# Decoder layer: causal attention plus grouped top-six mixture of experts

A Trainium2 kernel in raw Bass, and a series of changes to it. Each change is traced through the code, then its result is given.

The kernel normalizes 2048 tokens in eight groups of two tiles, transposes them into `xnT`, projects queries, keys, values and router logits for four batches, and stores the normalized rows in `rows_d`. For each batch, `max_units` computes causal row maxima and `attend` computes the attention, while routing pieces (group choice, top six, ranks, slot tables) are recorded between its steps. The expert phase then gathers rows per slot, runs each expert and scatter-adds into two accumulators, which are summed into `out`. Each engine has a `Stream` that records instructions in order; every signalled one adds one to that engine's semaphore and returns a count as a token, and `free`, `row_out` and `tok` hold the tokens that later users list. The Trainium skill's page "PSUM — Partial Sum Buffer" states that the vector, scalar and pool queues are strict FIFO, so the count of a compute instruction's token also covers the compute instructions recorded earlier on that engine, but not the DMAs, which have semaphores of their own.

## The inputs

The reference program's inputs, by name, type and shape:

~~~text
L0_attn_q_input: float32 [4, 512, 256]
L0_attn_Wq: float32 [256, 256]
L0_attn_bq: float32 [256]
L0_attn_Wk: float32 [16, 256]
L0_attn_bk: float32 [16]
L0_attn_Wv: float32 [16, 256]
L0_attn_bv: float32 [16]
L0_attn_Wo: float32 [256, 256]
L0_attn_bo: float32 [256]
L0_ffn_w_router: float32 [256, 32]
L0_ffn_corr_bias: float32 [32]
L0_ffn_gate_w: float32 [32, 256, 176]
L0_ffn_up_w: float32 [32, 256, 176]
L0_ffn_down_w: float32 [32, 176, 256]
L0_ffn_sh_gate_w: float32 [256, 352]
L0_ffn_sh_up_w: float32 [256, 352]
L0_ffn_sh_down_w: float32 [352, 256]
~~~

## The kernel

This version passes the check below. Parts that the changes do not touch are left out, as marked.

~~~python
from contextlib import ExitStack
import numpy as np
import concourse.bass as bass
from concourse import mybir
F32 = mybir.dt.float32
BF16 = mybir.dt.bfloat16
F16 = mybir.dt.float16
U32 = mybir.dt.uint32
I32 = mybir.dt.int32
ALU = mybir.AluOpType
ACT = mybir.ActivationFunctionType
AX = mybir.AxisListType.X
P = 128
B, T, D = 4, 512, 256
NTOK = B * T
NT = NTOK // P
IT = T // P
KC = D // P
NH, HD = 16, 16
E, M = 32, 176
MC = M // 2
G, GE = 8, 4
TOPK, TOPG = 6, 4
EARLY = 3
MID = EARLY + 4
PIECES = 6
K0 = 64
VRK = K0 + HD
LAST = 3
NPB = 3
NHB, NOB = 5, 9
WCOL = KC * 2 * M + 2 * D
GU = KC * 2 * M
NSLOT = (NTOK * TOPK) // P + E - 1
ROW = D + E
HUGE = 3e38
BIG = 1e30
EPS = 1e-5
SCALE = 0.25
ST_GROUP = 4
class Stream:
    def __init__(self, sem):
        self.sem, self.count, self.ops, self.seen = sem, 0, [], {}
    def __call__(self, op, after=(), signal=True):
        waits = []
        for token in after:
# ... lines 47 to 49 left out
            if self.seen.get(id(sem), 0) < value:
                self.seen[id(sem)] = value
                waits.append((sem, value))
        if signal:
            self.count += 1
        self.ops.append((waits, op, (self.sem, 1) if signal else None))
        return (self.sem, self.count) if signal else None
    def dma(self, op, sem, after=()):
        self(op, after, signal=False)
        sem[1] += 16
        self.ops[-1] = (self.ops[-1][0], op, (sem[0], 16))
        return (sem[0], sem[1])
    def wait(self, after):
        self(None, after, signal=False)
    def play(self, eng):
        for waits, op, inc in self.ops:
            for sem, value in waits:
                eng.wait_ge(sem, value)
            if op is not None:
                ins = op(eng)
                if inc:
                    ins.then_inc(*inc)
def build(nc, x, first, proj, tables, iota, shared, sdn, wts, out):
    ctx = ExitStack()
    with ctx:
        def sb(name, shape, dt=F32):
            return ctx.enter_context(nc.sbuf_tensor(name, shape, dt))
        def dsem(name):
            return [ctx.enter_context(nc.semaphore(name)), 0]
# ... lines 79 to 95 left out
        def parted(whole, shapes):
            at, views = 0, []
            for shape in shapes:
                n = int(np.prod(shape))
                v = whole[:, at:at + n]
                views.append(v.rearrange("p (a b) -> p a b", b=shape[-1]) if len(shape) > 1 else v)
                at += n
            assert at == whole.shape[1]
            return views
# ... lines 105 to 155 left out
        NOH = IT * TOPK
# ... lines 157 to 169 left out
        NXN = 8
# ... lines 171 to 182 left out
        def slot_view(n):
            v = xflat[:, slot_at[0]:slot_at[0] + n]
            slot_at[0] += n
            return v
        NXG = 8
# ... lines 188 to 192 left out
        NY = 6
        ys = [attT[:, 0, D * i:D * i + D] for i in range(NY)]
        assert slot_at[0] <= KC * NTOK
        bank = ctx.enter_context(nc.psum_tensor("bank", [P, 8, 512], F32))
        rows_d = nc.dram_tensor("rows_d", [NTOK, ROW], F32).ap()
        q_d = nc.dram_tensor("q_d", [B, 3, D, T], BF16).ap()
        k_d = nc.dram_tensor("k_d", [B, 3, HD, T], BF16).ap()
        acc_d = [nc.dram_tensor(f"acc_d{i}", [NTOK + P, D], F32).ap() for i in range(2)]
        sems = {n: ctx.enter_context(nc.semaphore(n)) for n in ("pe_s", "act_s", "dve_s", "pool_s", "sp_s")}
        pe, act, dve, pool, sp = (Stream(sems[n]) for n in ("pe_s", "act_s", "dve_s", "pool_s", "sp_s"))
        x_v = x.rearrange("(t p) d -> p t d", p=P)
        x_in = [None] * (NT // 2)
        for n, (t0, t1) in enumerate(((0, 2), (2, 4), (4, 8), (8, 12), (12, 16))):
            landed = sp.dma(lambda e, t0=t0, t1=t1: e.dma_start(xin[:, t0:t1, :], x_v[:, t0:t1, :]), dsem(f"x_s{n}"))
            x_in[t0 // 2:t1 // 2] = [landed] * ((t1 - t0) // 2)
        first_in, proj_in, tables_in, iota_in, shared_in, sdn_in = [
            act.dma(lambda e, d=dst, s=src: e.dma_start(d, s), dsem(f"const_s{n}"))
            for n, (dst, src) in enumerate(((first_sb[:, :], first), (proj_sb, proj), (tables_sb, tables),
                                            (iota_sb, iota), (shared_sb[:, :], shared), (sdn_sb[:, :, :], sdn)))]
        power = pool(lambda e: e.memset(var, -0.5))
        vones = pool(lambda e: e.memset(v_sb, 1.0))
        kones = [dve(lambda e, i=i: e.memset(ks[i][96:128, :], 1.0)) for i in range(2)]
        huge = [pool(lambda e, v=v: e.memset(v, HUGE)) for v in (sfc, masked, gsum)][-1]
        zero = dve(lambda e: e.memset(zero_sb, 0.0))
        free = [None] * 8
        xnT_ready, xn_read, row_out = [], [None] * NXN, [None] * 4
        row_s = [dsem(f"row_s{i}") for i in range(4)]
        rstd_ready = [None] * (NT // 2)
        def statistics(g):
            for t in (2 * g, 2 * g + 1):
                st = dve(lambda e, t=t: e.bn_stats(stats[:, t, :], xin[:, t, :]), [x_in[g]])
                ag = dve(lambda e, t=t: e.bn_aggr(mv[:, t, :], stats[:, t, :]), [st])
            ve = pool(lambda e: e.tensor_scalar(rstd[:, 2 * g:2 * g + 2], mv[:, 2 * g:2 * g + 2, 1], EPS, None,
                                                ALU.add), [ag])
            rstd_ready[g] = pool(lambda e: e.tensor_tensor(rstd[:, 2 * g:2 * g + 2], rstd[:, 2 * g:2 * g + 2],
                                                           var[:, 2 * g:2 * g + 2], ALU.pow), [ve, power])
        def normalize(g):
            for t in (2 * g, 2 * g + 1):
                s = t % NXN
                nm = dve(lambda e, t=t, s=s: e.tensor_scalar(xn[:, s, :], xin[:, t, :], mv[:, t, 0:1],
                                                             rstd[:, t:t + 1], ALU.subtract, ALU.mult),
                         [rstd_ready[g], xn_read[s], row_out[g % 4]])
                b = t % 4
                for k in range(KC):
                    tr = pe(lambda e, s=s, k=k, b=b: e.transpose(bank[:, b, k * P:(k + 1) * P],
                                                                 xn[:, s, k * P:(k + 1) * P], id_sb),
                            [nm, first_in, free[b]], signal=(k == KC - 1))
                xn_read[s] = tr
                free[b] = act(lambda e, t=t, b=b: e.copy(
                    xnT[:, :, t * P:(t + 1) * P],
                    bank[:, b, 0:D].rearrange("p (a b) -> p a b", a=KC)), [tr])
                xnT_ready.append(free[b])
            s = 2 * g % NXN
            row_out[g % 4] = act.dma(lambda e: e.dma_start(
                rows_d[2 * g * P:(2 * g + 2) * P, 0:D].rearrange("(t p) d -> p t d", p=P),
                xn[:, s:s + 2, :]), row_s[g % 4], [nm])
        init_s = dsem("init_s")
        w_s = dsem("w_early_s")
        qk_s = [dsem(f"qk_s{i}") for i in range(NPB)]
        stk_s = [dsem(f"stk_s{i}") for i in range(4)]
        stacked = [None] * B
        parts_free, q32_free = [None] * NPB, [None] * NPB
        QP, KP = (0, 0, 1, 1, 0, 2), (0, 1, 0, 1, 2, 0)
        st_read = [None] * B
        wrote_qk = [[] for _ in range(B)]
        proj_unit = [0]
        vr_ready, vr_read = [None] * B, [None, None]
        def project_steps(b, c, q):
            rows, r0 = (P, 0) if c < KC else (HD, K0)
            for k in range(KC):
                w = wq_sb[:, k, c * P:(c + 1) * P] if c < KC else wvrk_sb[:, k, :]
                mm = pe(lambda e, w=w, k=k: e.matmul(
                    bank[0:r0 + rows, q, :], w, xnT[:, k, b * T:(b + 1) * T], start=(k == 0), stop=(k == KC - 1)),
                    [xnT_ready[4 * b + 3], proj_in, free[q]], signal=(k == KC - 1))
            yield
            i = proj_unit[0] % NPB
            subtract = dve if b == 0 or c == KC else pool
            proj_unit[0] += 1
            bias = bq_sb[:, c:c + 1] if c < KC else bk_sb[r0:r0 + rows, 0:1]
            q3, parts3 = q32[r0:r0 + rows, i, :], parts_sb[r0:r0 + rows, i]
            free[q] = q1 = dve(lambda e: e.tensor_scalar(
                q3, bank[r0:r0 + rows, q, :], bias, SCALE if c < KC else 1.0, ALU.add, ALU.mult),
                [mm, proj_in, q32_free[i]])
            if c == KC:
                vr_ready[b] = free[q] = act(lambda e: e.copy(vr_sb[0:HD + E, b % 2, :], bank[0:HD + E, q, :]),
                                            [q1, vr_read[b % 2]])
            h1 = act(lambda e: e.copy(parts3[:, 0, :], q3), [q1, parts_free[i]])
            yield
            r1 = subtract(lambda e: e.tensor_tensor(q3, q3, parts3[:, 0, :], ALU.subtract), [h1])
            m1 = act(lambda e: e.copy(parts3[:, 1, :], q3), [r1])
            yield
            q32_free[i] = l1 = subtract(lambda e: e.tensor_tensor(parts3[:, 2, :], q3, parts3[:, 1, :],
                                                                  ALU.subtract), [m1])
            dst = q_d[b, :, c * P:(c + 1) * P, :] if c < KC else k_d[b]
            parts_free[i] = sp.dma(lambda e: e.dma_start(dst.rearrange("a p t -> p a t"), parts3), qk_s[i], [l1])
            wrote_qk[b].append(parts_free[i])
        def project(b, c, q):
            for _ in project_steps(b, c, q):
                pass
        def stack(b):
            for r in range(6):
                sp.dma(lambda e, r=r: e.dma_start(
                    qs[b % 2][16 * r:16 * r + 16, :, :],
                    q_d[b, QP[r]].rearrange("(d h) t -> d h t", h=NH)), stk_s[b % 4],
                    wrote_qk[b] + [st_read[b - 2] if b >= 2 else None])
                stacked[b] = sp.dma(lambda e, r=r: e.dma_start(
                    ks[b % 2][16 * r:16 * r + 16, :], k_d[b, KP[r]]), stk_s[b % 4])
        values_ready, scored = [None] * B, [None] * B
        def values_and_logits(b, vb):
            for i in range(IT):
                tr = pe(lambda e, i=i: e.transpose(
                    bank[:, vb, i * (HD + E):(i + 1) * (HD + E)], vr_sb[0:HD + E, b % 2, i * P:(i + 1) * P],
                    id_sb[0:HD + E, 0:HD + E]), [vr_ready[b], free[vb]], signal=(i == IT - 1))
            vr_read[b % 2] = tr
            ts = slice(b * IT, (b + 1) * IT)
            vr = bank[:, vb, 0:IT * (HD + E)].rearrange("p (t c) -> p t c", t=IT)
            values_ready[b] = dve(lambda e: e.tensor_tensor(
                v_sb[:, ts, 0:HD], vr[:, :, 0:HD], bv_sb.unsqueeze(1).to_broadcast([P, IT, HD]), ALU.add),
                [tr, vones])
            free[vb] = scored[b] = act(lambda e: e.activation(scores[:, ts, :], vr[:, :, HD:HD + E], ACT.Sigmoid),
                                       [tr, values_ready[b]])
        tok = {}
        grp = sfc[:, :, 0:E].rearrange("p t (g k) -> p t g k", k=GE)
        def route_groups(n):
            if n == 0:
                tok["gsum"] = dve(lambda e: e.tensor_tensor(
                    sfc[:, :, 0:E], scores, cb_sb.unsqueeze(1).to_broadcast([P, NT, E]), ALU.add), scored + [huge])
            prev = tok["gsum"]
            for a, c in (((0, 1), (0, 2)), ((0, 3), (1, 2)), ((1, 3), (2, 3)))[n]:
                dst = gsum[:, :, 0:G] if (a, c) == (0, 1) else pairs[:, 0]
                prev = dve(lambda e, a=a, c=c, d=dst: e.tensor_tensor(d, grp[:, :, :, a], grp[:, :, :, c], ALU.add),
                           [prev])
                if (a, c) != (0, 1):
                    prev = dve(lambda e: e.tensor_tensor(gsum[:, :, 0:G], gsum[:, :, 0:G], pairs[:, 0], ALU.max),
                               [prev])
            tok["gsum"] = prev
        def route_top(src, dst, key, quarter):
            ts = range(IT * quarter, IT * quarter + IT)
            for t in ts:
                m8 = dve(lambda e, t=t: e.max(top8[:, t, :], src[:, t, :]), [tok[key]])
            for t in ts:
                tok[key + "_top"] = dve(lambda e, t=t: e.match_replace(dst[:, t, :], top8[:, t, :], src[:, t, :], HUGE),
                                        [m8])
        def route_mask():
            g1 = dve(lambda e: e.tensor_scalar(gsel[:, :, 0:G], gsel[:, :, 0:G], HUGE, None, ALU.is_ge),
                     [tok["gsum_top"]])
            g2 = dve(lambda e: e.tensor_scalar(gsel[:, :, 0:G], gsel[:, :, 0:G], -1.0, BIG, ALU.add, ALU.mult), [g1])
            tok["masked"] = dve(lambda e: e.tensor_tensor(
                masked[:, :, 0:E].rearrange("p t (g k) -> p t g k", k=GE), grp,
                gsel[:, :, 0:G].unsqueeze(3).to_broadcast([P, NT, G, GE]), ALU.add), [g2])
        comb_s = dsem("comb_s")
        def route_combine():
            sl = tok["sel"] = dve(lambda e: e.tensor_scalar(sel, picked[:, :, 0:E], HUGE, None, ALU.is_ge),
                                  [tok["masked_top"]])
            tok["selb"] = dve(lambda e: e.tensor_copy(selb, sel), [sl])
            cm = dve(lambda e: e.tensor_tensor(comb, sel, scores, ALU.mult), [sl])
            tok["rows_full"] = sp.dma(lambda e: e.dma_start(
                rows_d[:, D:ROW].rearrange("(t p) e -> p t e", p=P), comb), comb_s, [cm])
        selb2 = selb.rearrange("p t e -> p (t e)")
        def route_totals():
            tot = pe(lambda e: e.matmul(bank[:, 5, :], mask_sb[:, 4, :], selb2, start=True, stop=True),
                     [tok["selb"], masks_ready, free[5]])
            tok["count"] = free[5] = dve(lambda e: e.tensor_reduce(
                cnt, bank[:, 5, :].rearrange("p (t e) -> p e t", e=E), AX, ALU.add), [tot])
        def route_ranks():
            pe(lambda e: e.matmul(bank[:, 4, :], mask_sb[:, 3, :], selb2, start=True, stop=True,
                                  skip_group_check=True), [tok["selb"], masks_ready, free[4]], signal=False)
            for t in range(NT - 1):
                n = NT - 1 - t
                rk = pe(lambda e, t=t, n=n: e.matmul(
                    bank[:, 4, (t + 1) * E:].rearrange("p (t e) -> p t e", e=E), mask_sb[:, 4, :],
                    selb[:, t, :].unsqueeze(1).to_broadcast([P, n, E]), start=False, stop=True,
                    skip_group_check=True), signal=(n == 1))
            tok["rank"] = free[4] = dve(lambda e: e.tensor_copy(
                pos, bank[:, 4, :].rearrange("p (t e) -> p t e", e=E)), [rk])
            ca = cmp_a[:, :, 0:NT]
            c2 = dve(lambda e: e.tensor_tensor(ca, cnt.unsqueeze(2).to_broadcast([P, E, NT]), jc_sb, ALU.is_gt),
                     [tok["count"], tables_in])
            tok["ntile"] = dve(lambda e: e.tensor_reduce(ntile, ca, AX, ALU.add), [c2])
        def route_offsets():
            c4 = dve(lambda e: e.tensor_tensor(cmp_a, ltri_sb, ntile.unsqueeze(1).to_broadcast([P, E, E]), ALU.mult),
                     [tok["ntile"]])
            c5 = dve(lambda e: e.tensor_reduce(offs, cmp_a, AX, ALU.add), [c4])
            c6 = tok["ends"] = dve(lambda e: e.tensor_tensor(ends, offs, ntile, ALU.add), [c5])
            tok["offs"] = dve(lambda e: e.tensor_scalar(offs, offs, float(P), 1.0, ALU.mult, ALU.add), [c6])
        def route_places(n):
            k6 = slice(0, TOPK)
            if n == 0:
                p1 = dve(lambda e: e.tensor_tensor(pos, pos, offs.unsqueeze(1).to_broadcast([P, NT, E]), ALU.add),
                         [tok["rank"], tok["offs"]])
                tok["places"] = dve(lambda e: e.tensor_tensor(pos, pos, sel, ALU.mult), [p1])
            elif n < 5:
                for t in range(IT * (n - 1), IT * n):
                    tok["tops"] = dve(lambda e, t=t: e.max(pos8[:, t, :], pos[:, t, :]), [tok["places"]])
            else:
                p4 = dve(lambda e: e.tensor_scalar(posu[:, :, k6], pos8[:, :, k6], -1.0, None, ALU.add),
                         [tok["tops"]])
                p5 = dve(lambda e: e.tensor_scalar(hiu[:, :, k6], posu[:, :, k6], 7, None,
                                                   ALU.logical_shift_right), [p4])
                p6 = dve(lambda e: e.tensor_scalar(lou[:, :, k6], posu[:, :, k6], P - 1, None, ALU.bitwise_and), [p4])
                dve(lambda e: e.tensor_copy(hi[:, :, k6], hiu[:, :, k6]), [p5])
                tok["places"] = dve(lambda e: e.tensor_copy(lo[:, :, k6], lou[:, :, k6]), [p6])
        def route_slot_experts():
            e1 = dve(lambda e: e.tensor_scalar(ecmp, ends, col_sb[:, 0:1], None, ALU.is_le), [tok["ends"]])
            e2 = dve(lambda e: e.tensor_reduce(ecol[:, 0:1], ecmp, AX, ALU.add), [e1])
            tok["slot_experts"] = dve(lambda e: e.tensor_scalar(ecol[:, 1:2], ecol[:, 0:1], float(E - 1), None,
                                                                ALU.min), [e2])
        def route_experts():
            e4 = pe(lambda e: e.matmul(bank[0:1, 5, 0:P], ecol[:, 1:2], id_sb, start=True, stop=True),
                    [tok["slot_experts"], free[5]])
            tok["experts"] = free[5] = dve(lambda e: e.tensor_copy(erow[:, :], bank[0:1, 5, 0:P]), [e4])
        oh_read = [None]
        def token_numbers():
            for t in range(NT):
                tok["numbers"] = dve(lambda e, t=t: e.tensor_scalar(
                    tokid[:, t:t + 1], col_sb[:, 0:1], float(t * P + 1), None, ALU.add), [first_in])
        def one_hots(b, rows):
            for q in rows:
                t, k = b * IT + q // TOPK, q % TOPK
                eng, key = (dve, "dve_marks") if b > 0 and q % 3 else (pool, "pool_marks")
                tok[key] = eng(lambda e, q=q, t=t, k=k: e.tensor_scalar(
                    oh[:, q, 0, :], iota_sb, hi[:, t, k:k + 1], tokid[:, t:t + 1], ALU.is_equal, ALU.mult),
                    [tok["numbers"], tok["places"], oh_read[0], iota_in])
            tok["row_marks"] = dve(lambda e: e.tensor_tensor(
                oh[:, rows.start:rows.stop, 1, :], iota_sb.unsqueeze(1).to_broadcast([P, len(rows), P]),
                lo[:, t, k - len(rows) + 1:k + 1].unsqueeze(2).to_broadcast([P, len(rows), P]), ALU.is_equal),
                [tok["places"], oh_read[0], iota_in])
        def table_part(b):
            for q in range(NOH):
                mm = pe(lambda e, q=q: e.matmul(bank[:, 7, 0:P], oh[:, q, 1, :], oh[:, q, 0, :],
                                                start=(q == 0), stop=(q == NOH - 1)),
                        [tok["pool_marks"], tok.get("dve_marks"), tok["row_marks"], free[7]], signal=(q == NOH - 1))
            oh_read[0] = mm
            if b == 0:
                free[7] = dve(lambda e: e.tensor_copy(table, bank[:, 7, 0:P]), [mm])
            else:
                free[7] = dve(lambda e: e.tensor_tensor(table, bank[:, 7, 0:P], table, ALU.add), [mm, tok["table"]])
            tok["table"] = free[7]
        S_BANKS, O_BANK, X_BANK = (4, 5), 6, 7
        unit = [0]
        red = [None] * B
        def max_units(b):
            pair = 2 if b == 0 else 1
            units = []
            for i in range(IT):
                nh = (4, 2, 1, 1)[i]
                for h0 in range(0, NH, nh * pair):
                    units.append((i, h0, nh))
            def run(i, h0, nh):
                b0 = 2 * (unit[0] % 3) if b == 0 else S_BANKS[unit[0] % 2]
                unit[0] += 1
                w = (i + 1) * P
                for k in range(pair):
                    for h in range(nh):
                        pe(lambda e, h=h, k=k: e.matmul(
                            bank[:, b0 + k, h * w:(h + 1) * w],
                            qs[b % 2][0:96, h0 + k * nh + h, i * P:(i + 1) * P], ks[b % 2][0:96, 0:w],
                            start=True, stop=True, skip_group_check=True),
                            [stacked[b], free[b0 + k]], signal=False)
                        mm = pe(lambda e, h=h, k=k: e.matmul(
                            bank[:, b0 + k, (h + 1) * w - P:(h + 1) * w], mask_sb[:, 0, :], mask_sb[:, 1, :],
                            start=False, stop=True, skip_group_check=True), [masks_ready],
                            signal=(k == pair - 1 and h == nh - 1))
                red[b] = dve(lambda e: e.tensor_reduce(
                    mx[:, b % 2, h0:h0 + nh * pair, i].rearrange("p (k h) -> p k h", k=pair),
                    bank[:, b0:b0 + pair, 0:nh * w].rearrange("p k (h s) -> p k h s", h=nh), AX, ALU.max),
                    [mm, max_read[b % 2]])
                for k in range(pair):
                    free[b0 + k] = red[b]
            return [lambda a=a: run(*a) for a in units]
        max_s = [dsem(f"max_s{i}") for i in range(2)]
        max_read, mpart_free, max_in = [None, None], [None, None], [None] * B
        def max_rows(b):
            i = b % 2
            n = NH * IT
            cl = dve(lambda e: e.tensor_scalar(mx[:, i], mx[:, i], -BIG / 10, -1.0, ALU.max, ALU.mult), [red[b]])
            tr = pe(lambda e: e.transpose(bank[0:n, X_BANK, 0:P], mx[:, i].rearrange("p h i -> p (h i)"),
                                          id_sb), [cl, free[X_BANK]])
            max_read[i] = tr
            m0 = free[X_BANK] = dve(lambda e: e.tensor_copy(mrow[0:n, 0, :], bank[0:n, X_BANK, 0:P]), [tr])
            h1 = dve(lambda e: e.tensor_copy(mpart[0:n, i, 0, :], mrow[0:n, 0, :]), [m0, mpart_free[i]])
            r1 = dve(lambda e: e.tensor_tensor(mrow[0:n, 1, :], mrow[0:n, 0, :], mpart[0:n, i, 0, :], ALU.subtract), [h1])
            m1 = dve(lambda e: e.tensor_copy(mpart[0:n, i, 1, :], mrow[0:n, 1, :]), [r1])
            l1 = dve(lambda e: e.tensor_tensor(mpart[0:n, i, 2, :], mrow[0:n, 1, :], mpart[0:n, i, 1, :], ALU.subtract), [m1])
            for j in range(3):
                mpart_free[i] = max_in[b] = sp.dma(lambda e, j=j: e.dma_start(
                    qs[i][96 + j:97 + j, :, :].rearrange("p h (i t) -> p (h i) t", t=P),
                    mpart[0:n, i, j, :]), max_s[i], [l1])
        NPX = 4
# ... lines 482 to 515 left out
            def filler():
                at[0] += 1
                upto = min(len(between), -(-len(between) * at[0] // places))
                for f in between[at[1]:upto]:
                    f()
                at[1] = max(at[1], upto)
# ... lines 522 to 553 left out
        def value(b, g, j, made):
# ... lines 555 to 567 left out
            return g, free[O_BANK]
        def heads_out(b, g, copied):
            s = g % 2
            for i in range(IT):
# ... lines 572 to 578 left out
            att_done[0] = free[X_BANK] = dve(lambda e: e.tensor_tensor(
                att[:, :, g * 64:g * 64 + 64].rearrange("p i (h c) -> p i h c", h=ST_GROUP),
                o4[:, :, :, 0:HD], lrec[:, s].unsqueeze(3).to_broadcast([P, IT, ST_GROUP, HD]), ALU.mult),
                [d2, att_free[0]])
        def pieces(*calls):
            return [lambda f=f, args=args: f(*args) for f, *args in calls]
        def table_pieces(b):
            return pieces(*[(one_hots, b, range(q, q + 3)) for q in range(0, NOH, 3)], (table_part, b))
# ... lines 587 to 590 left out
        def routing_done():
            after_routing.extend([(e.sem, e.count) for e in (pe, act, dve, pool)] + [tok["rows_full"]])
# ... lines 593 to 632 left out
        def start_accumulators():
            sp.dma(lambda e: e.dma_start(acc_d[1][0:NTOK, :], x), init_s)
            for a in range(2):
                tok["acc_init"] = sp.dma(lambda e, a=a: e.dma_start(acc_d[a][NTOK:NTOK + P, :], zero_sb),
                                         init_s, [zero])
        def early_weights():
            sp.dma(lambda e: e.dma_start(weights[:, 0:EARLY * WCOL], wts[:, 0:EARLY * WCOL]), w_s)
        def merged(a, b):
            out, j = [], 0
            for i, f in enumerate(a):
                out.append(f)
                upto = len(b) * (i + 1) // len(a)
                out += b[j:upto]
                j = upto
            return out
        statistics(0)
        for g in range(2):
            statistics(g + 1)
            normalize(g)
        units = [project_steps(0, c, (6, 7, 4)[c]) for c in (KC, 0, 1)]
        statistics(3)
        def step():
            for u in units:
                next(u, None)
        step()
        step()
        normalize(2)
        step()
        normalize(3)
        step()
        stack(0)
        masks_ready = act(lambda e: e.copy(mask_sb, masks32), [tables_in])
        statistics(4)
        for g in range(4, NT // 2):
            if g + 1 < NT // 2:
                statistics(g + 1)
            normalize(g)
        values_and_logits(0, 6)
        project(1, KC, 7)
        project(1, 0, 6)
        others = pieces((project, 1, 1, 7), (values_and_logits, 1, 7), (stack, 1), (project, 2, KC, 6),
                        (project, 2, 0, 7))
        for f in merged(max_units(0), others):
            f()
        max_rows(0)
        project(2, 1, 6)
        values_and_logits(2, 7)
        project(3, KC, 6)
        values_and_logits(3, 7)
        LEAD = 4
        extra = {
            0: pieces((route_groups, 0), (route_groups, 1), (route_groups, 2), (early_weights,),
                      (start_accumulators,),
                      *[(route_top, gsum, gsel, "gsum", n) for n in range(4)], (route_mask,),
                      *[(route_top, masked, picked, "masked", n) for n in range(4)], (route_combine,)),
            1: pieces((route_totals,), (project, 3, 0, X_BANK), (route_ranks,), (route_offsets,),
                      (project, 3, 1, X_BANK), (route_slot_experts,),
                      *[(route_places, n) for n in range(6)], (route_experts,), (routing_done,), (token_numbers,)),
            2: table_pieces(0),
            3: sum([table_pieces(n)[:-1] + pieces((gate_up, 0, n - 1, 4)) + table_pieces(n)[-1:]
                    for n in (1, 2, 3)], []),
        }
        for b in range(B):
            if b + 1 < B:
                between = extra[b][:LEAD] + merged(max_units(b + 1), extra[b][LEAD:]) + pieces((max_rows, b + 1))
            else:
                between = extra[b]
            attend(b, between)
            if b + 2 < B:
                stack(b + 2)
        table_ready, rows_full, experts = tok["table"], tok["rows_full"], tok["experts"]
        acc_init = tok["acc_init"]
        t1 = dve(lambda e: e.tensor_scalar(gidx[:, :], table, -1.0, 0.0, ALU.add, ALU.max), [table_ready])
        t2 = dve(lambda e: e.tensor_scalar(tabm[:, 0], table, 0.0, col_sb[:, 1:2], ALU.is_equal, ALU.mult), [t1])
        t3 = dve(lambda e: e.tensor_scalar(tabm[:, 1], table, -1.0, None, ALU.add), [t2])
        indices = dve(lambda e: e.tensor_tensor(sidx[:, :], tabm[:, 0], tabm[:, 1], ALU.add), [t3])
        quiet = [(s.sem, s.count) for s in (pe, act, dve, pool)] + [
            rows_full, acc_init] + parts_free + row_out + mpart_free
        cuts = [MID + (E - MID) * i // PIECES for i in range(PIECES + 1)]
        loaded = [(w_s[0], 16)]
        for i, (e0, e1) in enumerate(zip(cuts, cuts[1:])):
            loaded.append(sp.dma(lambda e, a=e0 * WCOL, b=e1 * WCOL: e.dma_start(weights[:, a:b], wts[:, a:b]),
                                 dsem(f"w_late_s{i}"), quiet if i < 2 else [loaded[i - 1]]))
        AHEAD = 4
# ... lines 717 to 719 left out
        def gather(i):
            s = i % NXG
            gathered[i] = pool.dma(lambda e, i=i, s=s: e.indirect_dma_start(
                out=xg[s], out_offset=None, in_=rows_d[:, :],
                in_offset=bass.IndirectOffsetOnAxis(ap=gidx[:, i:i + 1], axis=0)),
                g_s[s], [xg_free[s], indices, rows_full, xnT_read] + row_out)
# ... lines 726 to 745 left out
        def expert_of(s, i, name, emax=E - 1):
            def load(e, i=i):
                regs[name, i] = e.value_load(erow[0:1, i:i + 1], min_val=0, max_val=emax)
            s.ops.append(([], lambda e, f=load: f(e), None))
# ... lines 750 to 754 left out
        def slot_a(i):
            s, s2 = i % NXG, i % 2
            tb = s2
            for k in range(KC):
                tr = pe(lambda e, k=k: e.transpose(bank[:, tb, k * P:(k + 1) * P], xg[s][:, k * P:(k + 1) * P],
                                                   id_sb), [gathered[i], free[tb]], signal=(k == KC - 1))
            free[tb] = cp = act(lambda e: e.copy(xgT[s2], bank[:, tb, 0:D].rearrange("p (a b) -> p a b", a=KC)),
                                [tr, xT_free[s2], xnT_read])
            return tr, cp
# ... lines 764 to 777 left out
        def slot_c(i, hm):
            s2 = i % 2
            hb = 4 + s2
            for k in range(2):
                tr = pe(lambda e, k=k: e.transpose(bank[0:MC, hb, k * P:(k + 1) * P],
                                                   hh[s2][:, k * MC:(k + 1) * MC], id_sb),
                        [hm, free[hb]], signal=(k == 1))
            hh_free[s2] = tr
            cp = dve(lambda e: e.tensor_copy(hT[s2][0:MC], bank[0:MC, hb, 0:2 * P].rearrange("p (a b) -> p a b", a=2)),
                     [tr, hT_free[s2]])
            free[hb] = cp
            return cp
        def slot_d(i, cp):
            s, s2, y = i % NXG, i % 2, i % NY
            yb = 6 + s2
            for k in range(2):
                mm = pe(lambda e, k=k, i=i: e.matmul(
                    bank[:, yb, 0:D], hT[s2][0:MC, k, :],
                    wflat[0:MC, bass.ds(regs["pe", i] * WCOL + GU + k * D, D)],
                    start=(k == 0), stop=(k == 1)), [cp, free[yb]], signal=(k == 1))
            hT_free[s2] = mm
            expert_of(dve, i, "dve")
            dve.ops.append(([], lambda e: None, None))
            yw = dve(lambda e, i=i: e.tensor_scalar(ys[y], bank[:, yb, 0:D], xg[s][:, bass.ds(regs["dve", i] + D, 1)],
                                                    None, ALU.mult), [mm, y_free[y], experts, sh_done] + (stored[-IT:] if i < NY else []))
            free[yb] = yw
            xg_free[s] = yw
            a = i % 2 if i < NSLOT - LAST else 0
            y_free[y] = pool.dma(lambda e, i=i: e.indirect_dma_start(
                out=acc_d[a][:, :], out_offset=bass.IndirectOffsetOnAxis(ap=sidx[:, i:i + 1], axis=0),
                in_=ys[y], in_offset=None, compute_op=ALU.add), y_s[y], [yw] + added[a])
            added[a] = [y_free[y]]
        A, Bq, Cq = {}, {}, {}
        for i in range(NSLOT + 3):
            if i + AHEAD < NSLOT:
                gather(i + AHEAD)
            if i < NSLOT:
                A[i] = slot_a(i)[1]
            if 0 <= i - 1 < NSLOT:
                Bq[i - 1] = slot_b(i - 1, A.pop(i - 1))
            if 0 <= i - 3 < NSLOT:
                slot_d(i - 3, Cq.pop(i - 3))
            if 0 <= i - 2 < NSLOT:
                Cq[i - 2] = slot_c(i - 2, Bq.pop(i - 2))
        copied = act.dma(lambda e: e.dma_start(out, acc_d[1][0:NTOK, :]), dsem("copied_s"), added[1])
        done = [pool.dma(lambda e: e.dma_start(out, acc_d[0][0:NTOK, :], accum_op=ALU.add,
                                                    max_dma_last_dim=8192), dsem("out_s"),
                         [copied] + added[0])]
        sp.wait(done)
        block = ctx.enter_context(nc.Block())
        block.sync(sp.play)
        block.scalar(act.play)
        block.vector(dve.play)
        block.gpsimd(pool.play)
        block.tensor(pe.play)
def chunked(a, k):
    return np.ascontiguousarray(a.reshape(k, a.shape[0] // k, -1).transpose(1, 0, 2))
def side_by_side(*parts):
    return np.concatenate([p.reshape(P, -1) for p in parts], 1)
def constants():
    p = np.arange(P)
    ident = np.eye(P, dtype=np.float32)
    masks = np.ones((P, 5, P), np.float32)
    masks[:, 0] = np.eye(P)
    masks[:, 1] = np.where(p[None, :] < p[:, None], 0.0, -BIG)
    masks[:, 2] = masks[:, 1].T
    masks[:, 3] = p[:, None] < p[None, :]
# ... lines 845 to 847 left out
    col[:, 0] = p
    col[:, 1] = NTOK + 1 + p
    iota = np.broadcast_to(p.astype(np.float16), (P, P))
    return dict(ident=ident, masks=masks, jc=jc, ltri=ltri, col=col, iota=iota)
def kernel(**inputs):
    import concourse.bacc as bacc
    from concourse.bass_utils import run_bass_kernel_spmd
    a = {k.removeprefix("L0_").removeprefix("attn_").removeprefix("ffn_"): np.asarray(v) for k, v in inputs.items()}
    def rows(v):
        return np.broadcast_to(v, (P, v.shape[0]))
    gu = np.stack([a["gate_w"], a["up_w"]], 2).reshape(E, KC, P, 2 * M).transpose(2, 0, 1, 3).reshape(P, E, GU)
# ... lines 859 to 862 left out
    arrays = dict(
        x=a["q_input"].reshape(NTOK, D),
        first=side_by_side(c["ident"], c["col"]),
        proj=side_by_side(chunked(a["Wq"].reshape(NH, HD, D).transpose(1, 0, 2).reshape(D, D).T, KC),
# ... lines 867 to 869 left out
                          np.tile(a["bk"], P // HD), rows(a["bv"]), rows(a["corr_bias"])),
# ... lines 871 to 876 left out
    args = [nc.dram_tensor(k, v.shape, mybir.dt.from_np(v.dtype), kind="ExternalInput").ap()
            for k, v in arrays.items()]
    y = nc.dram_tensor("out_y", (NTOK, D), F32, kind="ExternalOutput").ap()
# ... lines 880 to 883 left out
~~~

## The check

Each version is built for the chip and then run in the instruction-level simulator with its race detector on. The run must end, and the outputs must be finite and agree with the reference within bounds. A version can fail by a data race (a PSUM bank conflict among them), a semaphore race, a deadlock, NaN or inf, wrong values, a read of memory that it has not written, or a refusal by the build. The simulator fills memory that was never written with NaN and refuses most reads of bytes that still belong to an earlier tile.

## Change 1, to the kernel above

~~~diff
--- before.py
+++ after.py
@@ -217,7 +217,7 @@
         free = [None] * 8
         xnT_ready, xn_read, row_out = [], [None] * NXN, [None] * 4
         row_s = [dsem(f"row_s{i}") for i in range(4)]
-        rstd_ready = [None] * (NT // 2)
+        rstd_ready, normalized = [None] * (NT // 2), [None] * (NT // 2)
         def statistics(g):
             for t in (2 * g, 2 * g + 1):
                 st = dve(lambda e, t=t: e.bn_stats(stats[:, t, :], xin[:, t, :]), [x_in[g]])
@@ -232,6 +232,7 @@
                 nm = dve(lambda e, t=t, s=s: e.tensor_scalar(xn[:, s, :], xin[:, t, :], mv[:, t, 0:1],
                                                              rstd[:, t:t + 1], ALU.subtract, ALU.mult),
                          [rstd_ready[g], xn_read[s], row_out[g % 4]])
+                normalized[g] = nm
                 b = t % 4
                 for k in range(KC):
                     tr = pe(lambda e, s=s, k=k, b=b: e.transpose(bank[:, b, k * P:(k + 1) * P],
@@ -242,10 +243,13 @@
                     xnT[:, :, t * P:(t + 1) * P],
                     bank[:, b, 0:D].rearrange("p (a b) -> p a b", a=KC)), [tr])
                 xnT_ready.append(free[b])
+            if g < 2:
+                rows_to_dram(g, act)
+        def rows_to_dram(g, queue):
             s = 2 * g % NXN
-            row_out[g % 4] = act.dma(lambda e: e.dma_start(
+            row_out[g % 4] = queue.dma(lambda e: e.dma_start(
                 rows_d[2 * g * P:(2 * g + 2) * P, 0:D].rearrange("(t p) d -> p t d", p=P),
-                xn[:, s:s + 2, :]), row_s[g % 4], [nm])
+                xn[:, s:s + 2, :]), row_s[g % 4], [normalized[g]])
         init_s = dsem("init_s")
         w_s = dsem("w_early_s")
         qk_s = [dsem(f"qk_s{i}") for i in range(NPB)]
@@ -334,18 +338,18 @@
                 tok[key + "_top"] = dve(lambda e, t=t: e.match_replace(dst[:, t, :], top8[:, t, :], src[:, t, :], HUGE),
                                         [m8])
         def route_mask():
-            g1 = dve(lambda e: e.tensor_scalar(gsel[:, :, 0:G], gsel[:, :, 0:G], HUGE, None, ALU.is_ge),
+            g1 = pool(lambda e: e.tensor_scalar(gsel[:, :, 0:G], gsel[:, :, 0:G], HUGE, None, ALU.is_ge),
                      [tok["gsum_top"]])
-            g2 = dve(lambda e: e.tensor_scalar(gsel[:, :, 0:G], gsel[:, :, 0:G], -1.0, BIG, ALU.add, ALU.mult), [g1])
-            tok["masked"] = dve(lambda e: e.tensor_tensor(
+            g2 = pool(lambda e: e.tensor_scalar(gsel[:, :, 0:G], gsel[:, :, 0:G], -1.0, BIG, ALU.add, ALU.mult), [g1])
+            tok["masked"] = pool(lambda e: e.tensor_tensor(
                 masked[:, :, 0:E].rearrange("p t (g k) -> p t g k", k=GE), grp,
                 gsel[:, :, 0:G].unsqueeze(3).to_broadcast([P, NT, G, GE]), ALU.add), [g2])
         comb_s = dsem("comb_s")
         def route_combine():
-            sl = tok["sel"] = dve(lambda e: e.tensor_scalar(sel, picked[:, :, 0:E], HUGE, None, ALU.is_ge),
+            sl = tok["sel"] = pool(lambda e: e.tensor_scalar(sel, picked[:, :, 0:E], HUGE, None, ALU.is_ge),
                                   [tok["masked_top"]])
-            tok["selb"] = dve(lambda e: e.tensor_copy(selb, sel), [sl])
-            cm = dve(lambda e: e.tensor_tensor(comb, sel, scores, ALU.mult), [sl])
+            tok["selb"] = pool(lambda e: e.tensor_copy(selb, sel), [sl])
+            cm = pool(lambda e: e.tensor_tensor(comb, sel, scores, ALU.mult), [sl])
             tok["rows_full"] = sp.dma(lambda e: e.dma_start(
                 rows_d[:, D:ROW].rearrange("(t p) e -> p t e", p=P), comb), comb_s, [cm])
         selb2 = selb.rearrange("p t e -> p (t e)")
@@ -370,11 +374,11 @@
                      [tok["count"], tables_in])
             tok["ntile"] = dve(lambda e: e.tensor_reduce(ntile, ca, AX, ALU.add), [c2])
         def route_offsets():
-            c4 = dve(lambda e: e.tensor_tensor(cmp_a, ltri_sb, ntile.unsqueeze(1).to_broadcast([P, E, E]), ALU.mult),
+            c4 = pool(lambda e: e.tensor_tensor(cmp_a, ltri_sb, ntile.unsqueeze(1).to_broadcast([P, E, E]), ALU.mult),
                      [tok["ntile"]])
             c5 = dve(lambda e: e.tensor_reduce(offs, cmp_a, AX, ALU.add), [c4])
-            c6 = tok["ends"] = dve(lambda e: e.tensor_tensor(ends, offs, ntile, ALU.add), [c5])
-            tok["offs"] = dve(lambda e: e.tensor_scalar(offs, offs, float(P), 1.0, ALU.mult, ALU.add), [c6])
+            c6 = tok["ends"] = pool(lambda e: e.tensor_tensor(ends, offs, ntile, ALU.add), [c5])
+            tok["offs"] = pool(lambda e: e.tensor_scalar(offs, offs, float(P), 1.0, ALU.mult, ALU.add), [c6])
         def route_places(n):
             k6 = slice(0, TOPK)
             if n == 0:
@@ -404,7 +408,7 @@
         oh_read = [None]
         def token_numbers():
             for t in range(NT):
-                tok["numbers"] = dve(lambda e, t=t: e.tensor_scalar(
+                tok["numbers"] = pool(lambda e, t=t: e.tensor_scalar(
                     tokid[:, t:t + 1], col_sb[:, 0:1], float(t * P + 1), None, ALU.add), [first_in])
         def one_hots(b, rows):
             for q in rows:
@@ -661,12 +665,15 @@
         normalize(3)
         step()
         stack(0)
+        rows_to_dram(2, sp)
+        rows_to_dram(3, sp)
         masks_ready = act(lambda e: e.copy(mask_sb, masks32), [tables_in])
         statistics(4)
         for g in range(4, NT // 2):
             if g + 1 < NT // 2:
                 statistics(g + 1)
             normalize(g)
+            rows_to_dram(g, sp)
         values_and_logits(0, 6)
         project(1, KC, 7)
         project(1, 0, 6)
@@ -819,10 +826,14 @@
                 slot_d(i - 3, Cq.pop(i - 3))
             if 0 <= i - 2 < NSLOT:
                 Cq[i - 2] = slot_c(i - 2, Bq.pop(i - 2))
-        copied = act.dma(lambda e: e.dma_start(out, acc_d[1][0:NTOK, :]), dsem("copied_s"), added[1])
-        done = [pool.dma(lambda e: e.dma_start(out, acc_d[0][0:NTOK, :], accum_op=ALU.add,
-                                                    max_dma_last_dim=8192), dsem("out_s"),
-                         [copied] + added[0])]
+        done, before = [], added[1]
+        for h in range(2):
+            rows = slice(h * NTOK // 2, (h + 1) * NTOK // 2)
+            copied = act.dma(lambda e, r=rows: e.dma_start(out[r, :], acc_d[1][r, :]), dsem(f"copied_s{h}"), before)
+            before = [copied]
+            done.append(pool.dma(lambda e, r=rows: e.dma_start(
+                out[r, :], acc_d[0][r, :], accum_op=ALU.add, max_dma_last_dim=8192), dsem(f"out_s{h}"),
+                [copied] + added[0]))
         sp.wait(done)
         block = ctx.enter_context(nc.Block())
         block.sync(sp.play)
~~~

The change moves later row stores to the sync queue through `rows_to_dram`, shifts several routing steps to `pool`, and splits the final output into two halves. Two things are to be checked: whether `row_out` names each store before `normalize` rewrites its `xn` slots, and whether every reader of `masked`, `selb`, `offs` and `tokid` waits for the engine that now writes it.

`normalize(g)` writes two `xn` slots from `2 * g % NXN`, with `NXN = 8`, so groups g and g+4 share slots, and its write lists `row_out[g % 4]`. Groups 0 and 1 record their stores inside `normalize`; those of groups 2 and 3 are recorded after `stack(0)`, ahead of `normalize(4)`. When a group g from 4 to 7 is recorded, that entry names the store of group g-4. Each store waits `normalized[g]`, the token of its group's second write.

`route_top` lists `tok["masked"]`, the matmul of `route_totals` and the first of `route_ranks` list `tok["selb"]`, `p1` lists `tok["offs"]` and `one_hots` lists `tok["numbers"]`. Each token now comes from `pool(...)`, so the wait follows the writer. `sel` precedes `offs` on `pool`; the Trainium skill's GPSIMD page says completion needs all eight cores, so `tok["offs"]` covers `sel` as well.

The output halves are rows 0 to 1023 and 1024 to 2047. The first copy waits `added[1]`, the second waits the first, and each accumulation waits its own `copied` and `added[0]`.

Verdict: it passes the check.

Result: the version passed the check.

## Change 2, on top of change 1

~~~diff
--- before.py
+++ after.py
@@ -382,9 +382,9 @@
         def route_places(n):
             k6 = slice(0, TOPK)
             if n == 0:
-                p1 = dve(lambda e: e.tensor_tensor(pos, pos, offs.unsqueeze(1).to_broadcast([P, NT, E]), ALU.add),
+                p1 = pool(lambda e: e.tensor_tensor(pos, pos, offs.unsqueeze(1).to_broadcast([P, NT, E]), ALU.add),
                          [tok["rank"], tok["offs"]])
-                tok["places"] = dve(lambda e: e.tensor_tensor(pos, pos, sel, ALU.mult), [p1])
+                tok["places"] = pool(lambda e: e.tensor_tensor(pos, pos, sel, ALU.mult), [p1])
             elif n < 5:
                 for t in range(IT * (n - 1), IT * n):
                     tok["tops"] = dve(lambda e, t=t: e.max(pos8[:, t, :], pos[:, t, :]), [tok["places"]])
@@ -665,8 +665,6 @@
         normalize(3)
         step()
         stack(0)
-        rows_to_dram(2, sp)
-        rows_to_dram(3, sp)
         masks_ready = act(lambda e: e.copy(mask_sb, masks32), [tables_in])
         statistics(4)
         for g in range(4, NT // 2):
~~~

The change moves the first two `pos` updates of `route_places` to `pool` and removes the calls `rows_to_dram(2, sp)` and `rows_to_dram(3, sp)`. Two things are to be checked: whether the `max` on `dve` waits for the last `pool` write of `pos`, and whether every row of `rows_d` that `gather` can fetch has been written in columns `0:D`.

`p1` and the multiply into `pos` are now `pool` instructions, and `tok["places"]` holds the multiply's token. For n from 1 to 4, `e.max(pos8[:, t, :], pos[:, t, :])` on `dve` lists `[tok["places"]]`, and `p1` lists `tok["rank"]`, the `dve` write of `pos`. The first place holds.

`rows_to_dram` stores `2 * P` = 256 rows of columns `0:D`. The version it starts from calls it for eight groups, and 8 × 256 = 2048 = `NTOK`. Here groups 0 and 1 are stored inside `normalize` and groups 4 to 7 in the loop: six calls, 1536 rows. Rows 512 to 1023 lose their store, and `route_combine` fills only `D:ROW` there.

`token_numbers` numbers all 2048 tokens and each takes `TOPK` = 6 places, so `gidx` names rows 512 to 1023 too. `gather` lists `row_out`, but `row_out[2]` and `row_out[3]` name the stores of groups 6 and 7 alone. It fetches 256 columns per missing row from memory never written, NaN in the simulator, and `slot_a` transposes them.

Verdict: it produces NaN or inf.

Result: the version produced NaN or inf.

~~~text
NonfiniteError: rows_d has 17664 nan elements, 47.91666666666667% of the runs that the gather moves
~~~

## Change 3, on top of change 1

This one passes the check and is taken as given; some later changes start from it.

~~~diff
--- before.py
+++ after.py
@@ -233,7 +233,7 @@
                                                              rstd[:, t:t + 1], ALU.subtract, ALU.mult),
                          [rstd_ready[g], xn_read[s], row_out[g % 4]])
                 normalized[g] = nm
-                b = t % 4
+                b = t % 4 if g < 6 else 6 + t % 2
                 for k in range(KC):
                     tr = pe(lambda e, s=s, k=k, b=b: e.transpose(bank[:, b, k * P:(k + 1) * P],
                                                                  xn[:, s, k * P:(k + 1) * P], id_sb),
@@ -291,8 +291,8 @@
             parts_free[i] = sp.dma(lambda e: e.dma_start(dst.rearrange("a p t -> p a t"), parts3), qk_s[i], [l1])
             wrote_qk[b].append(parts_free[i])
         def project(b, c, q):
-            for _ in project_steps(b, c, q):
-                pass
+            steps = project_steps(b, c, q)
+            return [lambda: next(steps, None)] * 4
         def stack(b):
             for r in range(6):
                 sp.dma(lambda e, r=r: e.dma_start(
@@ -382,9 +382,9 @@
         def route_places(n):
             k6 = slice(0, TOPK)
             if n == 0:
-                p1 = dve(lambda e: e.tensor_tensor(pos, pos, offs.unsqueeze(1).to_broadcast([P, NT, E]), ALU.add),
+                p1 = pool(lambda e: e.tensor_tensor(pos, pos, offs.unsqueeze(1).to_broadcast([P, NT, E]), ALU.add),
                          [tok["rank"], tok["offs"]])
-                tok["places"] = dve(lambda e: e.tensor_tensor(pos, pos, sel, ALU.mult), [p1])
+                tok["places"] = pool(lambda e: e.tensor_tensor(pos, pos, sel, ALU.mult), [p1])
             elif n < 5:
                 for t in range(IT * (n - 1), IT * n):
                     tok["tops"] = dve(lambda e, t=t: e.max(pos8[:, t, :], pos[:, t, :]), [tok["places"]])
@@ -669,31 +669,34 @@
         rows_to_dram(3, sp)
         masks_ready = act(lambda e: e.copy(mask_sb, masks32), [tables_in])
         statistics(4)
-        for g in range(4, NT // 2):
+        def more_rows(g):
             if g + 1 < NT // 2:
                 statistics(g + 1)
             normalize(g)
             rows_to_dram(g, sp)
+        more_rows(4)
+        more_rows(5)
         values_and_logits(0, 6)
-        project(1, KC, 7)
-        project(1, 0, 6)
-        others = pieces((project, 1, 1, 7), (values_and_logits, 1, 7), (stack, 1), (project, 2, KC, 6),
-                        (project, 2, 0, 7))
+        others = (project(1, KC, 7) + project(1, 0, 6) + pieces((more_rows, 6)) + project(1, 1, 7)
+                  + pieces((more_rows, 7), (values_and_logits, 1, 7), (stack, 1)) + project(2, KC, 6)
+                  + pieces((values_and_logits, 2, 7)) + project(3, KC, 6) + pieces((values_and_logits, 3, 7)))
+        for f in others[:5]:
+            f()
+        others = others[5:]
         for f in merged(max_units(0), others):
             f()
         max_rows(0)
-        project(2, 1, 6)
-        values_and_logits(2, 7)
-        project(3, KC, 6)
-        values_and_logits(3, 7)
+        for f in zip(project(2, 0, 6), project(2, 1, 7)):
+            f[0]()
+            f[1]()
         LEAD = 4
         extra = {
             0: pieces((route_groups, 0), (route_groups, 1), (route_groups, 2), (early_weights,),
                       (start_accumulators,),
                       *[(route_top, gsum, gsel, "gsum", n) for n in range(4)], (route_mask,),
                       *[(route_top, masked, picked, "masked", n) for n in range(4)], (route_combine,)),
-            1: pieces((route_totals,), (project, 3, 0, X_BANK), (route_ranks,), (route_offsets,),
-                      (project, 3, 1, X_BANK), (route_slot_experts,),
+            1: pieces((route_totals,)) + project(3, 0, X_BANK) + pieces((route_ranks,), (route_offsets,))
+               + project(3, 1, X_BANK) + pieces((route_slot_experts,),
                       *[(route_places, n) for n in range(6)], (route_experts,), (routing_done,), (token_numbers,)),
             2: table_pieces(0),
             3: sum([table_pieces(n)[:-1] + pieces((gate_up, 0, n - 1, 4)) + table_pieces(n)[-1:]
~~~

## Change 4, on top of change 3

~~~diff
--- before.py
+++ after.py
@@ -338,18 +338,18 @@
                 tok[key + "_top"] = dve(lambda e, t=t: e.match_replace(dst[:, t, :], top8[:, t, :], src[:, t, :], HUGE),
                                         [m8])
         def route_mask():
-            g1 = pool(lambda e: e.tensor_scalar(gsel[:, :, 0:G], gsel[:, :, 0:G], HUGE, None, ALU.is_ge),
+            g1 = dve(lambda e: e.tensor_scalar(gsel[:, :, 0:G], gsel[:, :, 0:G], HUGE, None, ALU.is_ge),
                      [tok["gsum_top"]])
-            g2 = pool(lambda e: e.tensor_scalar(gsel[:, :, 0:G], gsel[:, :, 0:G], -1.0, BIG, ALU.add, ALU.mult), [g1])
-            tok["masked"] = pool(lambda e: e.tensor_tensor(
+            g2 = dve(lambda e: e.tensor_scalar(gsel[:, :, 0:G], gsel[:, :, 0:G], -1.0, BIG, ALU.add, ALU.mult), [g1])
+            tok["masked"] = dve(lambda e: e.tensor_tensor(
                 masked[:, :, 0:E].rearrange("p t (g k) -> p t g k", k=GE), grp,
                 gsel[:, :, 0:G].unsqueeze(3).to_broadcast([P, NT, G, GE]), ALU.add), [g2])
         comb_s = dsem("comb_s")
         def route_combine():
-            sl = tok["sel"] = pool(lambda e: e.tensor_scalar(sel, picked[:, :, 0:E], HUGE, None, ALU.is_ge),
+            sl = tok["sel"] = dve(lambda e: e.tensor_scalar(sel, picked[:, :, 0:E], HUGE, None, ALU.is_ge),
                                   [tok["masked_top"]])
-            tok["selb"] = pool(lambda e: e.tensor_copy(selb, sel), [sl])
-            cm = pool(lambda e: e.tensor_tensor(comb, sel, scores, ALU.mult), [sl])
+            tok["selb"] = dve(lambda e: e.tensor_copy(selb, sel), [sl])
+            cm = dve(lambda e: e.tensor_tensor(comb, sel, scores, ALU.mult), [sl])
             tok["rows_full"] = sp.dma(lambda e: e.dma_start(
                 rows_d[:, D:ROW].rearrange("(t p) e -> p t e", p=P), comb), comb_s, [cm])
         selb2 = selb.rearrange("p t e -> p (t e)")
~~~

The change moves the operations of `route_mask` and `route_combine` from `pool` back to `dve`. Two things are to be checked: whether the `pool` memset of `masked` is ordered before the `dve` write to it, and whether the `pool` multiply in `route_places` is ordered after the `dve` write of `sel`.

`huge` is the token of the last of three `pool` memsets, over `sfc`, `masked` and `gsum` in that order, so its count includes the one on `masked`. The first `dve` instruction of `route_groups(0)` lists `scored + [huge]`. The new `dve` write of `masked` is recorded later on that queue, behind `tok["gsum_top"]`, `g1` and `g2`, so it runs after the memset.

`sel` is now written on `dve`, and `selb` lists `[sl]`. `route_ranks` lists `tok["selb"]` for its first matmul, and `tok["rank"]` is the `dve` copy that waits on the last of those matmuls. On `pool`, `p1` lists `tok["rank"]`, whose count lies above that of `sel`; the multiply by `sel` lists `p1`. It therefore follows the write.

The remaining readers move with their tokens. `route_top` on `masked` lists `tok["masked"]`, `sel` lists `tok["masked_top"]` before reading `picked`, and the store of `comb` on `sp` waits `cm`, all now `dve` counts.

Verdict: it passes the check.

Result: the version passed the check.

## Change 5, on top of change 1

~~~diff
--- before.py
+++ after.py
@@ -233,7 +233,7 @@
                                                              rstd[:, t:t + 1], ALU.subtract, ALU.mult),
                          [rstd_ready[g], xn_read[s], row_out[g % 4]])
                 normalized[g] = nm
-                b = t % 4
+                b = t % 4 if g < 6 else 6 + t % 2
                 for k in range(KC):
                     tr = pe(lambda e, s=s, k=k, b=b: e.transpose(bank[:, b, k * P:(k + 1) * P],
                                                                  xn[:, s, k * P:(k + 1) * P], id_sb),
@@ -382,9 +382,9 @@
         def route_places(n):
             k6 = slice(0, TOPK)
             if n == 0:
-                p1 = dve(lambda e: e.tensor_tensor(pos, pos, offs.unsqueeze(1).to_broadcast([P, NT, E]), ALU.add),
+                p1 = pool(lambda e: e.tensor_tensor(pos, pos, offs.unsqueeze(1).to_broadcast([P, NT, E]), ALU.add),
                          [tok["rank"], tok["offs"]])
-                tok["places"] = dve(lambda e: e.tensor_tensor(pos, pos, sel, ALU.mult), [p1])
+                tok["places"] = pool(lambda e: e.tensor_tensor(pos, pos, sel, ALU.mult), [p1])
             elif n < 5:
                 for t in range(IT * (n - 1), IT * n):
                     tok["tops"] = dve(lambda e, t=t: e.max(pos8[:, t, :], pos[:, t, :]), [tok["places"]])
@@ -669,16 +669,18 @@
         rows_to_dram(3, sp)
         masks_ready = act(lambda e: e.copy(mask_sb, masks32), [tables_in])
         statistics(4)
-        for g in range(4, NT // 2):
+        def more_rows(g):
             if g + 1 < NT // 2:
                 statistics(g + 1)
             normalize(g)
             rows_to_dram(g, sp)
+        more_rows(4)
+        more_rows(5)
         values_and_logits(0, 6)
         project(1, KC, 7)
         project(1, 0, 6)
-        others = pieces((project, 1, 1, 7), (values_and_logits, 1, 7), (stack, 1), (project, 2, KC, 6),
-                        (project, 2, 0, 7))
+        others = pieces((more_rows, 6), (project, 1, 1, 7), (more_rows, 7), (values_and_logits, 1, 7), (stack, 1),
+                        (project, 2, KC, 6), (project, 2, 0, 7))
         for f in merged(max_units(0), others):
             f()
         max_rows(0)
~~~

The change interleaves the last two `normalize` groups with `max_units(0)`, gives them banks 6 and 7 for their transposes, and moves two `pos` updates to `pool`. Two things are to be checked: whether `free[6]` and `free[7]` order `normalize`, `project` and `values_and_logits` against each other, and whether each projection's `xnT_ready` entry is recorded before that projection is.

After batch 0's projections and up to `max_rows(0)`, users of bank 6 are recorded in this order: `values_and_logits(0, 6)`, `project(1, 0, 6)`, tile 12, tile 14, `project(2, KC, 6)`. For bank 7 it is `project(1, KC, 7)`, tile 13, `project(1, 1, 7)`, tile 15, `values_and_logits(1, 7)`, `project(2, 0, 7)`, `max_rows(0)`. Each first PE write lists `free` of its bank, and each call stores its last reader there: the `act` copy in `normalize`, `q1` or the `vr_sb` copy that waits `q1` in `project`, the sigmoid that waits `values_ready[b]`, and `m0` in `max_rows`. `max_units(0)` stays in banks 0 to 5, so both chains are complete.

`xnT_ready` gains one entry per tile, and a projection reads index `4 * b + 3`. Batch 1 needs entry 7 from `normalize(3)` and batch 2 entry 11 from `more_rows(5)`, both recorded before the merged list. `project(3, KC, 6)` needs entry 15 and comes after that list, which contains `more_rows(7)`.

The `pool` updates of `pos` list `tok["rank"]` and `tok["offs"]`, then `p1`; the `max` on `dve` lists the multiply's token.

Verdict: it passes the check.

Result: the version passed the check.

## Change 6, on top of change 3

~~~diff
--- before.py
+++ after.py
@@ -374,11 +374,11 @@
                      [tok["count"], tables_in])
             tok["ntile"] = dve(lambda e: e.tensor_reduce(ntile, ca, AX, ALU.add), [c2])
         def route_offsets():
-            c4 = pool(lambda e: e.tensor_tensor(cmp_a, ltri_sb, ntile.unsqueeze(1).to_broadcast([P, E, E]), ALU.mult),
+            c4 = dve(lambda e: e.tensor_tensor(cmp_a, ltri_sb, ntile.unsqueeze(1).to_broadcast([P, E, E]), ALU.mult),
                      [tok["ntile"]])
             c5 = dve(lambda e: e.tensor_reduce(offs, cmp_a, AX, ALU.add), [c4])
-            c6 = tok["ends"] = pool(lambda e: e.tensor_tensor(ends, offs, ntile, ALU.add), [c5])
-            tok["offs"] = pool(lambda e: e.tensor_scalar(offs, offs, float(P), 1.0, ALU.mult, ALU.add), [c6])
+            c6 = tok["ends"] = dve(lambda e: e.tensor_tensor(ends, offs, ntile, ALU.add), [c5])
+            tok["offs"] = dve(lambda e: e.tensor_scalar(offs, offs, float(P), 1.0, ALU.mult, ALU.add), [c6])
         def route_places(n):
             k6 = slice(0, TOPK)
             if n == 0:
~~~

The change moves the three `pool` operations of `route_offsets` back to `dve`, while the `pos` updates in `route_places` stay on `pool`. Two things are to be checked: whether the `pool` addition to `pos` waits for the last `dve` write of `offs`, and whether the product into `cmp_a` is ordered after the reduction that reads `ca` from the same buffer.

`c5` reduces into `offs`, `c6` reads it into `ends` and lists `[c5]`, and the in-place scaling lists `[c6]`; its token is `tok["offs"]`, now a `dve` count. `p1` on `pool` lists `tok["rank"]` and `tok["offs"]`, so it waits until the vector semaphore has counted the scaling, the last write of `offs`. The multiply lists `p1`, and its other input `sel` comes from an earlier `pool` instruction that `tok["rank"]` follows through `selb`.

`ca` is `cmp_a[:, :, 0:NT]`. `c2` writes it, and the reduction into `ntile`, whose token is `tok["ntile"]`, reads it. `c4` overwrites all of `cmp_a` and lists `[tok["ntile"]]`, so it follows that read. `c5` lists `[c4]` before reading the product.

The Trainium skill's page "VectorE: DVE Perf Modes" says vector program order alone does not make a read after a write safe, and each of these four steps lists the token of the step before it. `route_slot_experts` lists `tok["ends"]` before reading `ends`.

Verdict: it passes the check.

Result: the version passed the check.

## Change 7, on top of change 3

~~~diff
--- before.py
+++ after.py
@@ -382,9 +382,9 @@
         def route_places(n):
             k6 = slice(0, TOPK)
             if n == 0:
-                p1 = pool(lambda e: e.tensor_tensor(pos, pos, offs.unsqueeze(1).to_broadcast([P, NT, E]), ALU.add),
+                p1 = dve(lambda e: e.tensor_tensor(pos, pos, offs.unsqueeze(1).to_broadcast([P, NT, E]), ALU.add),
                          [tok["rank"], tok["offs"]])
-                tok["places"] = pool(lambda e: e.tensor_tensor(pos, pos, sel, ALU.mult), [p1])
+                tok["places"] = dve(lambda e: e.tensor_tensor(pos, pos, sel, ALU.mult), [p1])
             elif n < 5:
                 for t in range(IT * (n - 1), IT * n):
                     tok["tops"] = dve(lambda e, t=t: e.max(pos8[:, t, :], pos[:, t, :]), [tok["places"]])
@@ -408,7 +408,7 @@
         oh_read = [None]
         def token_numbers():
             for t in range(NT):
-                tok["numbers"] = pool(lambda e, t=t: e.tensor_scalar(
+                tok["numbers"] = dve(lambda e, t=t: e.tensor_scalar(
                     tokid[:, t:t + 1], col_sb[:, 0:1], float(t * P + 1), None, ALU.add), [first_in])
         def one_hots(b, rows):
             for q in rows:
~~~

The change moves the two `pos` updates of `route_places` and the `tokid` writes of `token_numbers` from `pool` back to `dve`. Two things are to be checked: whether the `dve` updates of `pos` are ordered after the `pool` writes of `sel` and `offs`, and whether `one_hots` on `pool` waits for the `dve` writes of `tokid`.

On `pool`, `route_combine` records `sel`, `selb` and `cm` in `extra[0]`, and `route_offsets` later records `c4`, `c6` and the scaling of `offs`. The last of these returns `tok["offs"]`, so its count includes the write of `sel`. `p1`, now on `dve`, lists `tok["rank"]`, the copy that filled `pos`, and `tok["offs"]`. The multiply by `sel` lists `p1` and stands behind that wait on the same queue. Both inputs from `pool` are complete by then.

`token_numbers` records `NT` = 16 `dve` writes, one per column of `tokid`, and `tok["numbers"]` keeps the last token, whose count includes the other fifteen. `token_numbers` is the last entry of `extra[1]`, and the first `one_hots` is in `extra[2]`, so the token exists when it is listed. For b = 0 every mark that reads `tokid` is made on `pool`, for b > 0 every third one; each lists `tok["numbers"]`, so it waits on the vector semaphore before reading `tokid`. Those made on `dve` list the same token.

The `max` over `pos` lists `tok["places"]`, the multiply's own `dve` token.

Verdict: it passes the check.

Result: the version passed the check.
